# Two-layer graph convolution with residuals and normalisation over a dense adjacency

A Trainium2 kernel in raw Bass, and a series of changes to it. Each change is traced through the code, then its result is given.

The kernel runs two layers, each over eight blocks of 512 output rows, and streams the adjacency of a block as 16 units through a ring of four `raw` slots. Outside the first two units, adjacency and feature operands are split into a high and a low `f32r` half: ScalarE writes the high half, VectorE or GpSimd the low half, and TensorE adds three products per tile into `ps_main`. In block 0 the features arrive in eight chunks through the stages `acc[:, 1, :]`, `res` and `tt`, and their halves stay in `xs`; in layer 1 the scaled result of layer 0, held in `zs` and part of `xs`, takes their place. While one block accumulates, the epilogue of the block before it applies weights, bias, ReLU, residual and row normalisation, using `ps_epi`, `tt` and `res`. All ordering between engines rests on counted semaphores such as `raw_full`, `h_ready`, `l_ready`, `unit_done` and `xl_ready`.

## The inputs

The reference program's inputs, by name, type and shape:

~~~text
x: float32 [4096, 256]
adj: float32 [4096, 4096]
L0_gnn_W_neigh: float32 [256, 256]
L0_gnn_b_neigh: float32 [256]
L0_gnn_W_self: float32 [256, 256]
L0_gnn_b_self: float32 [256]
L1_gnn_W: float32 [256, 256]
L1_gnn_b: float32 [256]
~~~

## The kernel

This version passes the check below.

~~~python
import numpy as np
import concourse.bass as bass
from concourse import mybir
from contextlib import ExitStack
N = 4096
F = 256
P = 128
FH = F // P
JT = N // P
IB = 512
NB = N // IB
TB = IB // P
UJ = 2
NU = JT // UJ
UW = UJ * IB
RING = 4
XC = 4
WHOLE = XC // UJ
ZOWN = JT - TB
HB = IB // 2
HT = TB // 2
TAIL = NU - RING
WARM = 7
EPS_DEG = 1e-5
EPS_NORM = 1e-5
TINY = 1e-35
def build(nc, x_nat, xt_in, adj_in, wn_in, bn_in, ws_in, bs_in, w1_in, b1_in, out):
    f32 = mybir.dt.float32
    f32r = mybir.dt.float32r
    ALU = mybir.AluOpType
    ACT = mybir.ActivationFunctionType
    ctx = ExitStack()
    with ctx:
        def sb(name, shape, dt=f32):
            return ctx.enter_context(nc.sbuf_tensor(name, shape, dt))
        def sem(name):
            return ctx.enter_context(nc.semaphore(name))
        x1_dram = nc.dram_tensor("x1_scratch", [NB, TB, P, F], f32, kind="Internal").ap()
        xs = sb("xs", [P, JT, 2, F], f32r)
        zs = sb("zs", [P, ZOWN, 2, F], f32r)
        raw = sb("raw", [P, RING, UW])
        hi = sb("hi", [P, RING, UW], f32r)
        lo = sb("lo", [P, RING, UW], f32r)
        acc = sb("acc", [P, 2, UW])
        st_hi = sb("st_hi", [P, FH, IB], f32r)
        st_lo = sb("st_lo", [P, FH, IB], f32r)
        xt = sb("xt_sb", [P, FH, IB])
        wn = sb("wn_sb", [P, 2, FH, F], f32r)
        ws = sb("ws_sb", [P, 2, FH, F], f32r)
        w1_hi, w1_lo = xs[:, TB], xs[:, TB + 1]
        res = sb("res", [P, TB, F])
        tt = sb("tt", [P, TB, F])
        bias0 = sb("bias0", [P, F])
        bias1 = sb("bias1", [P, F])
        bias_s = sb("bias_s", [P, F])
        ones = sb("ones", [P, 1])
        marks = sb("marks", [P, 3])
        root_in = sb("root_in", [P, 2 * TB])
        root = sb("root", [P, 2 * TB])
        inv_root = sb("inv_root", [P, 2 * TB])
        newton = sb("newton", [P, 2 * TB])
        rstd = inv_root[:, 0:TB]
        pos = sb("pos", [P, TB])
        rdeg = sb("rdeg", [P, TB])
        d_all = sb("d_all", [P, JT])
        d_cur = sb("d_cur", [P, TB])
        stats = sb("stats", [P, TB, 6])
        mv = sb("mv", [P, TB, 2])
        sums = sb("sums", [P, TB])
        nmean = sb("nmean", [P, TB])
        squares = sb("squares", [P, TB])
        nmr = sb("nmr", [P, TB])
        ps_main = [ctx.enter_context(nc.psum_tensor(f"ps_main{i}", [P, FH, IB], f32)) for i in range(2)]
        ps_epi = ctx.enter_context(nc.psum_tensor("ps_epi", [P, TB, 2 * F], f32))
        raw_full = [sem(f"raw_full{s}") for s in range(RING)]
        raw_head = sem("raw_head")
        x_first_full = [sem(f"x_first_full{i}") for i in range(3)]
        warm_set = sem("warm_set")
        part_ready, whole_ready = sem("part_ready"), sem("whole_ready")
        x_full = [sem(f"x_full{s}") for s in range(2)]
        wn_full, ws_full, w1_full, bias_full = sem("wn_full"), sem("ws_full"), sem("w1_full"), sem("bias_full")
        xt_full, res_full = sem("xt_full"), sem("res_full")
        tt_stored = sem("tt_stored")
        ones_set = sem("ones_set")
        xh_ready, xl_ready, xl_ready_pool = sem("xh_ready"), sem("xl_ready"), sem("xl_ready_pool")
        wh_ready, wl_ready = sem("wh_ready"), sem("wl_ready")
        xth_ready, xtl_ready = sem("xth_ready"), sem("xtl_ready")
        h_ready, l_ready, acc_done = sem("h_ready"), sem("l_ready"), sem("acc_done")
        acc_folded = sem("acc_folded")
        unit_done = sem("unit_done")
        sth_ready, stl_ready = sem("sth_ready"), sem("stl_ready")
        rs_summed, rs_copied = sem("rs_summed"), sem("rs_copied")
        tile_done, tile_read = sem("tile_done"), sem("tile_read")
        root_ready, root_taken = sem("root_ready"), sem("root_taken")
        mean_ready, squares_ready = sem("mean_ready"), sem("squares_ready")
        norm_ready = sem("norm_ready")
        x1_ready, zh_ready, z_ready = sem("x1_ready"), sem("zh_ready"), sem("z_ready")
        half_done, y_ready = sem("half_done"), sem("y_ready")
        dve_chain = sem("dve_chain")
        block = ctx.enter_context(nc.Block())
        def slot(u):
            return u % RING
        def is_last(e):
            return isinstance(e, int) and e == NB - 1
        def is_first(b):
            return isinstance(b, int) and b == 0
        def xt_unit(b):
            return 11 if is_first(b) else 9
        def x_stage(c):
            if c == 0:
                return acc[:, 1, :].rearrange("p (t f) -> p t f", t=XC)
            return (res, tt)[c % 2][:, :, :]
        on_dve, on_pool = (1, 2, 4, 6), (3, 5, 7, 0)
        def wait_x_split(eng, c):
            if c in on_dve:
                eng.wait_ge(xl_ready, on_dve.index(c) + 1)
            else:
                eng.wait_ge(xl_ready_pool, on_pool.index(c) + 1)
        def z_tile(t, e):
            if is_last(e):
                return xs[:, t:t + 1]
            return zs[:, bass.ds(e * TB + t, 1)]
        def partial(f):
            return xt[:, f, 0:HB]
        def whole(f):
            return xt[:, f, HB:IB]
        def moving_weight(layer, part, k):
            if layer == 0:
                return wn[:, part, k, :]
            return (w1_lo if part else w1_hi)[:, k, :]
        def stationary(layer, part, jt, f):
            if layer == 0:
                return xs[:, jt, part, f * P:(f + 1) * P]
            src = zs[:, jt] if jt < ZOWN else xs[:, jt - ZOWN]
            return src[:, part, f * P:(f + 1) * P]
        def layers(eng, one_block, last_epilogue):
            for layer in range(2):
                one_block(layer, 0, 0, None if layer == 0 else (0, NB - 1))
                with eng.Fori(1, NB - 1, 2) as b:
                    one_block(layer, b, 1, (layer, b - 1))
                    one_block(layer, b + 1, 0, (layer, b))
                one_block(layer, NB - 1, 1, (layer, NB - 2))
            last_epilogue((1, NB - 1))
        @block.sync
        def _(sp):
            def load_x(c):
                if c >= 3:
                    wait_x_split(sp, c - 2)
                sp.dma_start(x_stage(c), x_nat[c]).then_inc(x_full[c % 2], 16)
            def load_weights():
                sp.dma_start(xt[:, :, 0:F], wn_in).then_inc(wn_full, 16)
                sp.dma_start(xt[:, :, F:2 * F], ws_in).then_inc(ws_full, 16)
            def load_biases():
                for dst, src in ((bias0, bn_in), (bias_s, bs_in), (bias1, b1_in)):
                    sp.dma_start(dst[:, :], src.rearrange("(a n) -> a n", a=1).to_broadcast([P, F]))\
                      .then_inc(bias_full, 16)
            def load_xt(b, u):
                if u != (11 if is_first(b) else 3):
                    return
                if is_first(b):
                    sp.wait_ge(wl_ready, 2)
                sp.dma_start(xt[:, :, :], xt_in[b]).then_inc(xt_full, 16)
            def load_residual(layer, e):
                if layer == 1:
                    sp.wait_ge(tt_stored, (NB + 1) * 16)
                rows = x_nat[e] if layer == 0 else x1_dram[e].rearrange("t p f -> p t f")
                sp.dma_start(res[:, :, :], rows).then_inc(res_full, 16)
            def one_block(layer, b, parity, epi):
                g0 = b * NU + layer * NB * NU
                for u in range(NU):
                    if epi is None and u == 0:
                        sp.dma_start(raw[:, 0, 0:IB], adj_in[0, 0, :, 0:IB]).then_inc(raw_head, 16)
                        sp.dma_start(raw[:, 0, IB:UW], adj_in[0, 0, :, IB:UW]).then_inc(raw_full[0], 16)
                        continue
                    if not (epi is None and u < RING):
                        if epi is None and u - RING < WHOLE:
                            sp.wait_ge(unit_done, u - RING + 1)
                        else:
                            sp.wait_ge(l_ready, g0 + (u - RING + 1))
                        if layer == 0 or (is_first(b) and u < RING):
                            sp.wait_ge(acc_done, g0 + (u - RING + 1))
                    sp.dma_start(raw[:, slot(u), :], adj_in[b, u]).then_inc(raw_full[slot(u)], 16)
                    if layer == 0:
                        load_xt(b, u)
                    if epi is None:
                        if u % 2 == 1 and u < NU - 1:
                            load_x((u + 1) // 2)
                        if u == 8:
                            load_weights()
                        if u == 12:
                            load_biases()
                    elif u == 2:
                        load_residual(*epi)
                        if layer == 1 and is_first(b):
                            sp.dma_start(xt[:, :, 0:F], w1_in).then_inc(w1_full, 16)
            def last_epilogue(epi):
                load_residual(*epi)
                for t in range(HT):
                    sp.wait_ge(x1_ready, (2 * NB - 1) * TB + t + 1)
                    sp.dma_start(out[NB - 1, t], tt[:, t, :]).then_inc(tt_stored, 16)
                sp.wait_ge(y_ready, 1)
                sp.dma_start(out[NB - 1, HT], tt[:, HT, :]).then_inc(tt_stored, 16)
                sp.wait_ge(tt_stored, (2 * NB + TB) * 16)
            layers(sp, one_block, last_epilogue)
        @block.gpsimd
        def _(pool):
            pool.memset(ones[:, :], 1.0).then_inc(ones_set, 1)
            pool.memset(marks[:, 0:1], 0.0).then_inc(tt_stored, 16)
            for c in on_pool:
                at = slice(c * XC, (c + 1) * XC)
                pool.wait_ge(xh_ready, c if c else JT // XC)
                pool.tensor_tensor(xs[:, at, 1, :], x_stage(c), xs[:, at, 0, :].bitcast(f32), ALU.subtract)\
                    .then_inc(xl_ready_pool, 1)
        @block.scalar
        def _(act):
            def split_hi(dst, src):
                return act.activation(dst, src, ACT.Copy)
            def prologue(b, v):
                if v == xt_unit(b):
                    act.wait_ge(xt_full, (b + 1) * 16)
                    if not is_first(b):
                        act.wait_ge(tile_done, b * TB)
                    split_hi(st_hi[:, :, :], xt[:, :, :]).then_inc(xth_ready, 1)
            def before_unit(n, parity, v):
                if v == 3:
                    act.wait_ge(unit_done, (n + 1) * NU)
                    split_hi(st_hi[:, :, :], ps_main[parity][:, :, :]).then_inc(sth_ready, 1)
            def square_tiles(n, pair):
                act.wait_ge(mean_ready, n * 2 + (pair + 1))
                for t in (2 * pair, 2 * pair + 1):
                    act.activation(ps_epi[:, t, 0:F], tt[:, t, :], ACT.Square, bias=nmean[:, t:t + 1],
                                   accum_out=squares[:, t:t + 1]).then_inc(squares_ready, 1)
            def norm_tile(n, t):
                if t == 0:
                    act.wait_ge(norm_ready, n + 1)
                act.activation(tt[:, t, :], tt[:, t, :], ACT.Identity, bias=nmr[:, t:t + 1],
                               scale=rstd[:, t:t + 1]).then_inc(x1_ready, 1)
            def z_hi(n, e, t):
                act.wait_ge(x1_ready, n * TB + (t + 1))
                act.activation(z_tile(t, e)[:, 0, 0, :], tt[:, t, :], ACT.Copy,
                               scale=d_cur[:, t:t + 1]).then_inc(zh_ready, 1)
            def after_unit(layer, e, v):
                n = e + layer * NB
                if v in (8, 10):
                    square_tiles(n, v // 2 - 4)
                if v == 11:
                    act.wait_ge(root_ready, n + 1)
                    m = 2 * TB if layer == 0 else TB
                    act.activation(root[:, 0:m], root_in[:, 0:m], ACT.Sqrt).then_inc(root_taken, 1)
                if v == 13:
                    norm_tile(n, 0)
                    norm_tile(n, 1)
                    if layer == 0:
                        z_hi(n, e, 0)
                if v == 14:
                    norm_tile(n, 2)
                    norm_tile(n, 3)
                    if layer == 0:
                        z_hi(n, e, 1)
                if v == 15:
                    if layer == 0:
                        z_hi(n, e, 2)
                        z_hi(n, e, 3)
                    act.wait_ge(x1_ready, (n + 1) * TB)
                    dst = (x1_dram if layer == 0 else out)[e]
                    act.dma_start(dst.rearrange("t p f -> p t f"), tt[:, :, :]).then_inc(tt_stored, 16)
            def one_block(layer, b, parity, epi):
                g0 = b * NU + layer * NB * NU
                k0 = b * (NU // RING) + layer * NB * (NU // RING)
                for u in range(NU):
                    if epi is None:
                        if u % 2 == 0 and u > 0:
                            c = u // 2
                            act.wait_ge(x_full[c % 2], 16 * ((c + 1) // 2))
                            split_hi(xs[:, c * XC:(c + 1) * XC, 0, :], x_stage(c)).then_inc(xh_ready, 1)
                        if u == NU - 1:
                            for full in x_first_full:
                                act.wait_ge(full, 16)
                            split_hi(xs[:, 0:XC, 0, :], x_stage(0)).then_inc(xh_ready, 1)
                        if u == 8:
                            act.wait_ge(wn_full, 16)
                            split_hi(wn[:, 0], xt[:, :, 0:F]).then_inc(wh_ready, 1)
                            act.wait_ge(ws_full, 16)
                            split_hi(ws[:, 0], xt[:, :, F:2 * F]).then_inc(wh_ready, 1)
                    else:
                        before_unit(epi[1] + epi[0] * NB, 1 - parity, u)
                        if layer == 1 and is_first(b) and u == 6:
                            act.wait_ge(w1_full, 16)
                            split_hi(w1_hi, xt[:, :, 0:F]).then_inc(wh_ready, 1)
                    if layer == 0:
                        prologue(b, u)
                    if epi is None and u < WHOLE:
                        continue
                    act.wait_ge(raw_full[slot(u)], (k0 + (u // RING + 1)) * 16)
                    if not (epi is None and u < RING):
                        act.wait_ge(unit_done, g0 + (u - RING + 1))
                    split_hi(hi[:, slot(u), :], raw[:, slot(u), :]).then_inc(h_ready, 1)
                    if epi is not None:
                        after_unit(*epi, u)
            def last_epilogue(epi):
                def stationary_hi(f):
                    act.wait_ge(half_done, f + 1)
                    split_hi(st_hi[:, f, 0:HB], ps_main[1][:, f, 0:HB]).then_inc(sth_ready, 1)
                def keep_partial(f):
                    act.wait_ge(stl_ready, 2 * NB + f)
                    act.activation(partial(f), ps_main[1][:, f, HB:IB], ACT.Copy).then_inc(part_ready, 1)
                def stationary_hi_late(f):
                    act.wait_ge(whole_ready, f + 1)
                    split_hi(st_hi[:, f, HB:IB], whole(f)).then_inc(sth_ready, 1)
                def square_root(h):
                    act.wait_ge(root_ready, 2 * NB + h)
                    at = slice(h * HT, (h + 1) * HT)
                    act.activation(root[:, at], root_in[:, at], ACT.Sqrt).then_inc(root_taken, 1)
                def normalise(h, t):
                    act.wait_ge(norm_ready, 2 * NB + h)
                    act.activation(tt[:, t, :], tt[:, t, :], ACT.Identity, bias=nmr[:, t:t + 1],
                                   scale=rstd[:, t:t + 1]).then_inc(x1_ready, 1)
                stationary_hi(0)
                stationary_hi(1)
                keep_partial(0)
                keep_partial(1)
                square_root(0)
                stationary_hi_late(0)
                stationary_hi_late(1)
                normalise(0, 0)
                normalise(0, 1)
                square_root(1)
                normalise(1, TB - 1)
                act.wait_ge(x1_ready, (2 * NB - 1) * TB + HT + 1)
                act.dma_start(out[NB - 1, TB - 1], tt[:, TB - 1, :]).then_inc(tt_stored, 16)
            for i, at in enumerate((slice(0, 1), slice(1, 2), slice(2, XC))):
                act.dma_start(x_stage(0)[:, at, :], x_nat[0, :, at, :]).then_inc(x_first_full[i], 16)
            act.wait_ge(ones_set, 1)
            act.activation(marks[:, 1:2], ones[:, :], ACT.Copy).then_inc(h_ready, WHOLE)
            layers(act, one_block, last_epilogue)
        LINKS = (2 + 2 * TB + 4, 1 + TB + 4)
        @block.vector
        def _(dve):
            links = [0, 0]
            def link(ins):
                links[0] += 1
                return ins.then_inc(dve_chain, 1)
            def linked(but=0):
                dve.wait_ge(dve_chain, links[1] + links[0] - but)
            def split_lo(dst, src, hi_part):
                return dve.tensor_tensor(dst, src, hi_part.bitcast(f32), ALU.subtract)
            def prologue(b, v, p):
                if (v, p) == (xt_unit(b), 1):
                    dve.wait_ge(xth_ready, b + 1)
                    split_lo(st_lo[:, :, :], xt[:, :, :], st_hi[:, :, :]).then_inc(xtl_ready, 1)
            def begin(layer, e):
                links[0], links[1] = 0, e * LINKS[layer] + (NB * LINKS[0] if layer else 0)
            def degrees(e, p):
                sums_of_rows = ps_epi[:, TB - 1, 0:TB]
                if p == 0:
                    dve.wait_ge(rs_summed, e + 1)
                    link(dve.tensor_scalar(rdeg[:, :], sums_of_rows, EPS_DEG, None, ALU.add))
                if p == 1:
                    dve.tensor_scalar(pos[:, :], sums_of_rows, 0.0, None, ALU.is_gt)
                    linked()
                    link(dve.reciprocal(rdeg[:, :], rdeg[:, :]))
                if p == 2:
                    dve.tensor_scalar(root_in[:, TB:2 * TB], sums_of_rows, TINY, None, ALU.max)\
                       .then_inc(rs_copied, 1)
            def scale_product(layer, n, t):
                dve.wait_ge(tile_done, n * TB + (t + 1))
                if t == 0:
                    dve.wait_ge(tt_stored, (n + 1) * 16)
                    linked()
                ins = dve.scalar_tensor_tensor(
                    out=tt[:, t, :], in0=ps_epi[:, t, 0:F], scalar=(rdeg, d_cur)[layer][:, t:t + 1],
                    in1=(bias0, bias1)[layer][:, :], op0=ALU.mult, op1=ALU.add)
                if layer == 0:
                    link(ins)
                else:
                    ins.then_inc(tile_read, 1)
            def add_self(n, t):
                linked()
                dve.tensor_tensor(tt[:, t, :], ps_epi[:, t, F:2 * F], tt[:, t, :], ALU.add)\
                   .then_inc(tile_read, 1)
            def add_residual(n, t):
                if t == 0:
                    dve.wait_ge(res_full, (n + 1) * 16)
                dve.wait_ge(tile_read, n * TB + (t + 1))
                link(dve.scalar_tensor_tensor(out=tt[:, t, :], in0=tt[:, t, :], scalar=0.0, in1=res[:, t, :],
                                              op0=ALU.max, op1=ALU.add, accum_out=sums[:, t:t + 1]))
            def negate_means(pair):
                linked()
                at = slice(2 * pair, 2 * pair + 2)
                dve.tensor_scalar(nmean[:, at], sums[:, at], -1.0 / F, None, ALU.mult).then_inc(mean_ready, 1)
            def root_argument(n):
                dve.wait_ge(squares_ready, (n + 1) * TB)
                dve.tensor_scalar(root_in[:, 0:TB], squares[:, :], 1.0 / F, EPS_NORM, ALU.mult, ALU.add)\
                   .then_inc(root_ready, 1)
            def newton_step(layer, n, step):
                m = 2 * TB if layer == 0 else TB
                r, q, a = inv_root[:, 0:m], newton[:, 0:m], root_in[:, 0:m]
                if step == 0:
                    dve.wait_ge(root_taken, n + 1)
                    link(dve.reciprocal(r, root[:, 0:m]))
                if step == 1:
                    linked()
                    link(dve.scalar_tensor_tensor(out=q, in0=a, scalar=-0.5, in1=r, op0=ALU.mult, op1=ALU.mult))
                if step == 2:
                    linked()
                    link(dve.tensor_tensor(q, q, r, ALU.mult))
                if step == 3:
                    linked()
                    link(dve.scalar_tensor_tensor(out=r, in0=q, scalar=1.5, in1=r, op0=ALU.add, op1=ALU.mult))
            def norm_scales(layer, e):
                linked()
                if layer == 0:
                    r_sum = inv_root[:, TB:2 * TB]
                    dve.tensor_tensor(d_cur[:, :], r_sum, pos[:, :], ALU.mult)
                    dve.tensor_tensor(d_all[:, bass.ds(e * TB, TB)], r_sum, pos[:, :], ALU.mult)
                dve.tensor_tensor(nmr[:, :], nmean[:, :], rstd, ALU.mult).then_inc(norm_ready, 1)
            def z_lo(n, e, t):
                dve.wait_ge(zh_ready, n * TB + (t + 1))
                z = z_tile(t, e)
                dve.scalar_tensor_tensor(out=z[:, 0, 1, :], in0=tt[:, t, :], scalar=d_cur[:, t:t + 1],
                                         in1=z[:, 0, 0, :].bitcast(f32), op0=ALU.mult,
                                         op1=ALU.subtract).then_inc(z_ready, 1)
            def epilogue(layer, e, parity, v, p):
                n = e + layer * NB
                if (v, p) == (0, 0):
                    begin(layer, e)
                if (v, p) == (0, 1) and layer == 0:
                    dve.wait_ge(acc_done, (e + 1) * NU)
                    a = acc[:, parity, :]
                    dve.tensor_tensor(a[:, 0:IB], a[:, 0:IB], a[:, IB:UW], ALU.add).then_inc(acc_folded, 1)
                if (v, p) == (3, 0):
                    dve.wait_ge(sth_ready, n + 1)
                    split_lo(st_lo[:, :, :], ps_main[parity][:, :, :], st_hi[:, :, :]).then_inc(stl_ready, 1)
                if v == 4 and layer == 0:
                    degrees(e, p)
                if (v, p) == (4, 0) and layer == 1:
                    link(dve.tensor_copy(d_cur[:, :], d_all[:, bass.ds(e * TB, TB)]))
                if 5 <= v < 5 + TB:
                    if p == 0:
                        scale_product(layer, n, v - 5)
                    if p == 1 and layer == 0:
                        add_self(n, v - 5)
                    if p == 2:
                        add_residual(n, v - 5)
                if v in (7, 9) and p == 1:
                    negate_means((v - 7) // 2)
                if (v, p) == (11, 0):
                    root_argument(n)
                if (v, p) == (11, 2):
                    newton_step(layer, n, 0)
                if v == 12:
                    newton_step(layer, n, p + 1)
                if (v, p) == (13, 0):
                    norm_scales(layer, e)
                if v == 15 and layer == 0:
                    z_lo(n, e, p)
                    if p == 2:
                        z_lo(n, e, 3)
            def one_block(layer, b, parity, epi):
                g0 = b * NU + layer * NB * NU
                def place(u, p):
                    if epi is not None:
                        epilogue(*epi, 1 - parity, u, p)
                    if layer == 0:
                        prologue(b, u, p)
                for u in range(NU):
                    if epi is None:
                        if u % 2 == 0 and u // 2 in on_dve:
                            c = u // 2
                            at = slice(c * XC, (c + 1) * XC)
                            dve.wait_ge(xh_ready, c)
                            split_lo(xs[:, at, 1, :], x_stage(c), xs[:, at, 0, :]).then_inc(xl_ready, 1)
                        if u == 8:
                            for i, (w, cols) in enumerate(((wn, slice(0, F)), (ws, slice(F, 2 * F)))):
                                dve.wait_ge(wh_ready, i + 1)
                                split_lo(w[:, 1], xt[:, :, cols], w[:, 0]).then_inc(wl_ready, 1)
                        if u == 15:
                            dve.wait_ge(bias_full, 48)
                            dve.tensor_tensor(bias0[:, :], bias0[:, :], bias_s[:, :], ALU.add)
                    elif layer == 1 and is_first(b) and u == 6:
                        dve.wait_ge(wh_ready, 3)
                        split_lo(w1_lo, xt[:, :, 0:F], w1_hi).then_inc(wl_ready, 1)
                    place(u, 0)
                    if epi is None and u < WHOLE:
                        if u == 0:
                            dve.wait_ge(raw_head, 16)
                        dve.wait_ge(raw_full[slot(u)], 16)
                    else:
                        dve.wait_ge(h_ready, g0 + (u + 1))
                        split_lo(lo[:, slot(u), :], raw[:, slot(u), :], hi[:, slot(u), :]).then_inc(l_ready, 1)
                    place(u, 1)
                    if layer == 0:
                        a = acc[:, parity, :]
                        if u == 1:
                            if epi is not None:
                                wait_x_split(dve, 0)
                            dve.tensor_tensor(a, raw[:, slot(0), :], raw[:, slot(1), :], ALU.add)\
                               .then_inc(acc_done, 2)
                        if u > 1:
                            dve.wait_ge(acc_done, g0 + u)
                            dve.tensor_tensor(a, a, raw[:, slot(u), :], ALU.add).then_inc(acc_done, 1)
                    place(u, 2)
                assert epi is None or links[0] == LINKS[epi[0]], links
            def last_epilogue(epi):
                layer, e = epi
                n = e + layer * NB
                begin(layer, e)
                link(dve.tensor_copy(d_cur[:, :], d_all[:, e * TB:(e + 1) * TB]))
                def stationary_lo(f):
                    dve.wait_ge(sth_ready, n + 1 + f)
                    split_lo(st_lo[:, f, 0:HB], ps_main[1][:, f, 0:HB], st_hi[:, f, 0:HB]).then_inc(stl_ready, 1)
                def add_partial(f):
                    dve.wait_ge(part_ready, f + 1)
                    dve.wait_ge(half_done, FH + f + 1)
                    dve.tensor_tensor(whole(f), ps_main[0][:, f, 0:HB], partial(f), ALU.add).then_inc(whole_ready, 1)
                def stationary_lo_late(f):
                    dve.wait_ge(sth_ready, n + 1 + FH + f)
                    split_lo(st_lo[:, f, HB:IB], whole(f), st_hi[:, f, HB:IB]).then_inc(stl_ready, 1)
                def statistics(t):
                    linked(but=1 if t % HT == 0 else 0)
                    link(dve.bn_stats(stats[:, t, :], tt[:, t, :]))
                def rows(h):
                    t = h * HT
                    scale_product(layer, n, t)
                    scale_product(layer, n, t + 1)
                    add_residual(n, t)
                    add_residual(n, t + 1)
                    statistics(t)
                    statistics(t + 1)
                    linked()
                    dve.bn_aggr(mv[:, t, :], stats[:, t, :])
                    link(dve.bn_aggr(mv[:, t + 1, :], stats[:, t + 1, :]))
                    linked()
                    at = slice(t, t + HT)
                    dve.tensor_scalar(root_in[:, at], mv[:, at, 1], EPS_NORM, None, ALU.add).then_inc(root_ready, 1)
                def scales(h):
                    at = slice(h * HT, (h + 1) * HT)
                    r, q, a = inv_root[:, at], newton[:, at], root_in[:, at]
                    dve.wait_ge(root_taken, 2 * NB + h)
                    link(dve.reciprocal(r, root[:, at]))
                    linked()
                    link(dve.scalar_tensor_tensor(out=q, in0=a, scalar=-0.5, in1=r, op0=ALU.mult, op1=ALU.mult))
                    linked()
                    link(dve.tensor_tensor(q, q, r, ALU.mult))
                    linked()
                    link(dve.scalar_tensor_tensor(out=r, in0=q, scalar=1.5, in1=r, op0=ALU.add, op1=ALU.mult))
                    linked()
                    dve.scalar_tensor_tensor(out=nmr[:, at], in0=mv[:, at, 0], scalar=-1.0, in1=r,
                                             op0=ALU.mult, op1=ALU.mult).then_inc(norm_ready, 1)
                stationary_lo(0)
                stationary_lo(1)
                rows(0)
                add_partial(0)
                stationary_lo_late(0)
                scales(0)
                add_partial(1)
                stationary_lo_late(1)
                rows(1)
                scales(1)
                dve.wait_ge(norm_ready, 2 * NB + 1)
                dve.tensor_scalar(tt[:, HT, :], tt[:, HT, :], rstd[:, HT:HT + 1], nmr[:, HT:HT + 1],
                                  ALU.mult, ALU.add).then_inc(y_ready, 1)
            dve.memset(xs[:, JT - 1, :, :].bitcast(f32), 0.0).then_inc(warm_set, 1)
            dve.memset(marks[:, 2:3], 0.0).then_inc(l_ready, WHOLE)
            layers(dve, one_block, last_epilogue)
        @block.tensor
        def _(pe):
            def product(ps, rows, weight):
                passes = [(st_hi, 0), (st_hi, 1), (st_lo, 0)]
                for k in range(FH):
                    for q, (st, part) in enumerate(passes):
                        last = pe.matmul(ps, st[:, k, rows], weight(part, k),
                                         start=(k == 0 and q == 0), stop=(k == FH - 1 and q == 2))
                return last
            def prologue(b, u):
                t = u - xt_unit(b)
                if 0 <= t < TB:
                    if t == 0:
                        pe.wait_ge(wl_ready, 2)
                        pe.wait_ge(xtl_ready, b + 1)
                    product(ps_epi[:, t, F:2 * F], slice(t * P, (t + 1) * P), lambda part, k: ws[:, part, k, :])
            def epilogue(layer, e, parity, u):
                n = e + layer * NB
                if u == 0 and layer == 0:
                    pe.wait_ge(acc_folded, e + 1)
                    pe.wait_ge(ones_set, 1)
                    for t in range(TB):
                        last = pe.matmul(ps_epi[:, TB - 1, t:t + 1], acc[:, parity, t * P:(t + 1) * P],
                                         ones[:, :], start=True, stop=True)
                    last.then_inc(rs_summed, 1)
                if 1 <= u < 1 + TB:
                    t = u - 1
                    if t == 0:
                        pe.wait_ge(stl_ready, n + 1)
                    if t == TB - 1 and layer == 0:
                        pe.wait_ge(rs_copied, e + 1)
                    product(ps_epi[:, t, 0:F], slice(t * P, (t + 1) * P),
                            lambda part, k: moving_weight(layer, part, k)).then_inc(tile_done, 1)
            def one_block(layer, b, parity, epi):
                g0 = b * NU + layer * NB * NU
                ps = ps_main[parity]
                ends = layer == 1 and is_last(b)
                if epi is None:
                    pe.wait_ge(warm_set, 1)
                    for _ in range(WARM):
                        pe.matmul(ps_main[1][:, 0, :], xs[:, JT - 1, 0, 0:P], xs[:, JT - 1, :, :].rearrange("p a f -> p (a f)"),
                                  start=True, stop=True)
                elif layer == 0:
                    wait_x_split(pe, 0)
                for u in range(TAIL if ends else NU):
                    if epi is None and u < WHOLE:
                        for q, f in [(q, f) for q in range(UJ) for f in range(FH)]:
                            if f == 0:
                                if u == 0:
                                    pe.wait_ge(x_first_full[q], 16)
                                    pe.wait_ge(raw_full[0] if q else raw_head, 16)
                                elif q == 0:
                                    pe.wait_ge(x_first_full[2], 16)
                                    pe.wait_ge(raw_full[slot(u)], 16)
                            jt = u * UJ + q
                            last = pe.matmul(ps[:, f, :], x_stage(0)[:, jt, f * P:(f + 1) * P],
                                             raw[:, slot(u), q * IB:(q + 1) * IB], start=(jt == 0), stop=False)
                        last.then_inc(unit_done, 1)
                        continue
                    if epi is None and u % 2 == 0:
                        wait_x_split(pe, u // 2)
                    if layer == 1 and epi[0] == 0:
                        pe.wait_ge(z_ready, UJ * (u + 1))
                    if layer == 1 and epi[0] == 1 and u == 0:
                        pe.wait_ge(wl_ready, 3)
                    pe.wait_ge(l_ready, g0 + (u + 1))
                    for f, q in [(f, q) for f in range(FH) for q in range(UJ)]:
                        jt = u * UJ + q
                        cols = slice(q * IB, (q + 1) * IB)
                        for i, (part, mov) in enumerate(((0, hi), (0, lo), (1, hi))):
                            last = pe.matmul(ps[:, f, :], stationary(layer, part, jt, f), mov[:, slot(u), cols],
                                             start=(jt == 0 and i == 0), stop=(jt == JT - 1 and i == 2))
                    last.then_inc(unit_done, 1)
                    if epi is not None:
                        epilogue(*epi, 1 - parity, u)
                    if layer == 0:
                        prologue(b, u)
            def last_epilogue(epi):
                n = 2 * NB - 1
                g0 = n * NU
                def half_unit(h, f, u):
                    if (h, f) == (0, 0):
                        pe.wait_ge(z_ready, UJ * (u + 1))
                        pe.wait_ge(l_ready, g0 + (u + 1))
                    for q in range(UJ):
                        jt = u * UJ + q
                        cols = slice(q * IB + h * HB, q * IB + (h + 1) * HB)
                        for i, (part, mov) in enumerate(((0, hi), (0, lo), (1, hi))):
                            last = pe.matmul(ps_main[1 - h][:, f, 0:HB], stationary(1, part, jt, f),
                                             mov[:, slot(u), cols], start=(h == 1 and jt == TAIL * UJ and i == 0),
                                             stop=(jt == JT - 1 and i == 2))
                    if u == NU - 1:
                        last.then_inc(half_done, 1)
                def half_product(h, k):
                    pe.wait_ge(stl_ready, n + 1 + h * FH + k)
                    for t in range(h * HT, (h + 1) * HT):
                        for q, (st, part) in enumerate(((st_hi, 0), (st_hi, 1), (st_lo, 0))):
                            last = pe.matmul(ps_epi[:, t, 0:F], st[:, k, t * P:(t + 1) * P],
                                             moving_weight(1, part, k),
                                             start=(k == 0 and q == 0), stop=(k == FH - 1 and q == 2))
                        if k == FH - 1:
                            last.then_inc(tile_done, 1)
                for f in range(FH):
                    for u in range(TAIL, NU):
                        half_unit(0, f, u)
                half_unit(1, 0, TAIL)
                half_unit(1, 0, TAIL + 1)
                half_product(0, 0)
                half_product(0, 1)
                half_unit(1, 0, TAIL + 2)
                half_unit(1, 0, TAIL + 3)
                for u in range(TAIL, NU):
                    half_unit(1, 1, u)
                half_product(1, 0)
                half_product(1, 1)
            layers(pe, one_block, last_epilogue)
def kernel(x, adj, L0_gnn_W_neigh, L0_gnn_b_neigh, L0_gnn_W_self, L0_gnn_b_self, L1_gnn_W, L1_gnn_b):
    import concourse.bacc as bacc
    from concourse.bass_utils import run_bass_kernel_spmd
    as_np = np.asarray
    x, adj = as_np(x), as_np(adj)
    def contraction_rows(w):
        return np.ascontiguousarray(w.reshape(FH, P, F).transpose(1, 0, 2))
    arrays = {
        "x_nat": np.ascontiguousarray(x.reshape(NB, TB, P, F).transpose(0, 2, 1, 3)),
        "xt": np.ascontiguousarray(x.T.reshape(FH, P, NB, IB).transpose(2, 1, 0, 3)),
        "adj_t": np.ascontiguousarray(adj.T.reshape(NU, UJ, P, NB, IB).transpose(3, 0, 2, 1, 4))
                   .reshape(NB, NU, P, UW),
        "wn": contraction_rows(as_np(L0_gnn_W_neigh).T),
        "bn": as_np(L0_gnn_b_neigh),
        "ws": contraction_rows(as_np(L0_gnn_W_self).T),
        "bs": as_np(L0_gnn_b_self),
        "w1": contraction_rows(as_np(L1_gnn_W)),
        "b1": as_np(L1_gnn_b),
    }
    nc = bacc.Bacc("TRN2", target_bir_lowering=False, num_devices=1)
    args = [nc.dram_tensor(name, a.shape, mybir.dt.from_np(a.dtype), kind="ExternalInput").ap()
            for name, a in arrays.items()]
    out = nc.dram_tensor("out", (NB, TB, P, F), mybir.dt.float32, kind="ExternalOutput").ap()
    build(nc, *args, out)
    r = run_bass_kernel_spmd(nc, [arrays], core_ids=[0])
    return r.results[0]["out"].reshape(N, F)
~~~

## The check

Each version is built for the chip and then run in the instruction-level simulator with its race detector on. The run must end, and the outputs must be finite and agree with the reference within bounds. A version can fail by a data race (a PSUM bank conflict among them), a semaphore race, a deadlock, NaN or inf, wrong values, a read of memory that it has not written, or a refusal by the build. The simulator fills memory that was never written with NaN and refuses most reads of bytes that still belong to an earlier tile.

## Change 1, to the kernel above

~~~diff
--- before.py
+++ after.py
@@ -606,7 +606,7 @@
                         pe.matmul(ps_main[1][:, 0, :], xs[:, JT - 1, 0, 0:P], xs[:, JT - 1, :, :].rearrange("p a f -> p (a f)"),
                                   start=True, stop=True)
                 elif layer == 0:
-                    wait_x_split(pe, 0)
+                    pe.wait_ge(xl_ready, JT // XC)
                 for u in range(TAIL if ends else NU):
                     if epi is None and u < WHOLE:
                         for q, f in [(q, f) for q in range(UJ) for f in range(FH)]:
~~~

The change makes the tensor engine, before each layer 0 block after the first, wait for `xl_ready` to reach `JT // XC` in place of calling `wait_x_split(pe, 0)`. Two things are to be checked: whether the increments of `xl_ready` reach the count that this wait names, and whether the low half of `xs` for chunk 0 is written before the matmuls of those blocks read it.

The vector engine's split under `if u % 2 == 0 and u // 2 in on_dve:` is the one instruction that increments `xl_ready`, and it is issued only where `epi is None`, in block 0 of layer 0. `on_dve` is `(1, 2, 4, 6)`, so the semaphore ends at 4. `JT // XC` is 32 // 4 = 8, so the tensor engine stops in front of block 1.

The other engines then run out of work. `unit_done` stays at 16, and ScalarE's unit 4 of block 1 needs 17. VectorE makes `l_ready` 20 with unit 3, then `degrees` waits for `rs_summed`, which the tensor engine increments only after unit 0. SP's unit 8 needs `l_ready` 21. No split is left to add to `xl_ready`.

Chunk 0's low half is written by GpSimd as the fourth increment of `xl_ready_pool`. The tensor engine's last wait on that semaphore asks for 3, for chunk 7, so its reads of tiles 0 to 3 in block 1 would also be unordered. The unmet count stands before those reads, and the deadlock comes first.

Verdict: it deadlocks.

Result: the version deadlocked.

~~~text
DeadlockException: Deadlock detected!
simulate(): machine quiescent with 7 timeline(s) still parked — deadlock:
  The program has branches, so an instruction said to be still to come may never run.
  Core 0: PE is stuck at I-5429 (FusedRegOps, just before kernel.py:636): xl_ready (Sem122) is 4 and must be >= 8. Everything found on this core that adds to it has run; DVE I-1849 (TensorTensor, kernel.py:346) is the last in program order.
  Core 0: SP is stuck at I-204 (EventSemaphore, just before kernel.py:182): l_ready (Sem129) is 20 and must be >= 21. DVE I-1878 (TensorTensor, kernel.py:346) adds 1 on each pass of its loop, and DVE is stuck in that loop at I-1902; 111 more instructions would add to it.
[cut]
~~~

## Change 2, to the kernel above

~~~diff
--- before.py
+++ after.py
@@ -82,7 +82,7 @@
         xt_full, res_full = sem("xt_full"), sem("res_full")
         tt_stored = sem("tt_stored")
         ones_set = sem("ones_set")
-        xh_ready, xl_ready, xl_ready_pool = sem("xh_ready"), sem("xl_ready"), sem("xl_ready_pool")
+        xh_ready, xl_ready = sem("xh_ready"), sem("xl_ready")
         wh_ready, wl_ready = sem("wh_ready"), sem("wl_ready")
         xth_ready, xtl_ready = sem("xth_ready"), sem("xtl_ready")
         h_ready, l_ready, acc_done = sem("h_ready"), sem("l_ready"), sem("acc_done")
@@ -110,12 +110,6 @@
             if c == 0:
                 return acc[:, 1, :].rearrange("p (t f) -> p t f", t=XC)
             return (res, tt)[c % 2][:, :, :]
-        on_dve, on_pool = (1, 2, 4, 6), (3, 5, 7, 0)
-        def wait_x_split(eng, c):
-            if c in on_dve:
-                eng.wait_ge(xl_ready, on_dve.index(c) + 1)
-            else:
-                eng.wait_ge(xl_ready_pool, on_pool.index(c) + 1)
         def z_tile(t, e):
             if is_last(e):
                 return xs[:, t:t + 1]
@@ -145,7 +139,7 @@
         def _(sp):
             def load_x(c):
                 if c >= 3:
-                    wait_x_split(sp, c - 2)
+                    sp.wait_ge(xl_ready, c - 2)
                 sp.dma_start(x_stage(c), x_nat[c]).then_inc(x_full[c % 2], 16)
             def load_weights():
                 sp.dma_start(xt[:, :, 0:F], wn_in).then_inc(wn_full, 16)
@@ -206,11 +200,6 @@
         def _(pool):
             pool.memset(ones[:, :], 1.0).then_inc(ones_set, 1)
             pool.memset(marks[:, 0:1], 0.0).then_inc(tt_stored, 16)
-            for c in on_pool:
-                at = slice(c * XC, (c + 1) * XC)
-                pool.wait_ge(xh_ready, c if c else JT // XC)
-                pool.tensor_tensor(xs[:, at, 1, :], x_stage(c), xs[:, at, 0, :].bitcast(f32), ALU.subtract)\
-                    .then_inc(xl_ready_pool, 1)
         @block.scalar
         def _(act):
             def split_hi(dst, src):
@@ -465,11 +454,14 @@
                         prologue(b, u, p)
                 for u in range(NU):
                     if epi is None:
-                        if u % 2 == 0 and u // 2 in on_dve:
+                        if u % 2 == 0 and u > 0:
                             c = u // 2
                             at = slice(c * XC, (c + 1) * XC)
                             dve.wait_ge(xh_ready, c)
                             split_lo(xs[:, at, 1, :], x_stage(c), xs[:, at, 0, :]).then_inc(xl_ready, 1)
+                        if u == NU - 1:
+                            dve.wait_ge(xh_ready, JT // XC)
+                            split_lo(xs[:, 0:XC, 1, :], x_stage(0), xs[:, 0:XC, 0, :]).then_inc(xl_ready, 1)
                         if u == 8:
                             for i, (w, cols) in enumerate(((wn, slice(0, F)), (ws, slice(F, 2 * F)))):
                                 dve.wait_ge(wh_ready, i + 1)
@@ -492,8 +484,6 @@
                     if layer == 0:
                         a = acc[:, parity, :]
                         if u == 1:
-                            if epi is not None:
-                                wait_x_split(dve, 0)
                             dve.tensor_tensor(a, raw[:, slot(0), :], raw[:, slot(1), :], ALU.add)\
                                .then_inc(acc_done, 2)
                         if u > 1:
@@ -606,7 +596,7 @@
                         pe.matmul(ps_main[1][:, 0, :], xs[:, JT - 1, 0, 0:P], xs[:, JT - 1, :, :].rearrange("p a f -> p (a f)"),
                                   start=True, stop=True)
                 elif layer == 0:
-                    wait_x_split(pe, 0)
+                    pe.wait_ge(xl_ready, JT // XC)
                 for u in range(TAIL if ends else NU):
                     if epi is None and u < WHOLE:
                         for q, f in [(q, f) for q in range(UJ) for f in range(FH)]:
@@ -623,7 +613,7 @@
                         last.then_inc(unit_done, 1)
                         continue
                     if epi is None and u % 2 == 0:
-                        wait_x_split(pe, u // 2)
+                        pe.wait_ge(xl_ready, u // 2)
                     if layer == 1 and epi[0] == 0:
                         pe.wait_ge(z_ready, UJ * (u + 1))
                     if layer == 1 and epi[0] == 1 and u == 0:
~~~

The change moves the low splits of chunks 3, 5, 7 and 0 from GpSimd to the vector engine and counts every split on `xl_ready`. Two things are to be checked: whether each `xl_ready` threshold in `load_x` and on the tensor engine names the chunk it guards, and whether the split reading `x_stage(0)` finishes before block 1 overwrites `acc[:, 1, :]` without `wait_x_split(dve, 0)`.

VectorE now splits chunk `c` at unit 2c for c = 1 to 7 and chunk 0 at unit 15, each adding 1 to `xl_ready`. Its queue is strict FIFO, as the Trainium skill's PSUM page states, so count k up to 7 means chunks 1 to k are split, and 8 adds chunk 0. `load_x(c)` refills the stage of chunk c - 2 and waits for c - 2; the split itself waited for `xh_ready`, so ScalarE has read that stage too. Units 2k and 2k + 1 read tiles 4k to 4k + 3, and the tensor engine waits for `u // 2` = k. Layer 0 blocks after the first wait for 8, which all eight splits reach.

The chunk 0 split reads `acc[:, 1, :]` at unit 15, ahead of that unit's accumulation on the same queue. `acc_done` gets 2 at unit 1 and 1 at each of units 2 to 15, making 16. In block 1, unit 0, VectorE waits `(e + 1) * NU` = 16 for it, so the split has finished before unit 1 writes `acc[:, 1, :]`. ScalarE's read was ordered by `xh_ready` 8.

Verdict: it passes the check.

Result: the version passed the check.

## Change 3, to the kernel above

~~~diff
--- before.py
+++ after.py
@@ -145,7 +145,7 @@
         def _(sp):
             def load_x(c):
                 if c >= 3:
-                    wait_x_split(sp, c - 2)
+                    sp.wait_ge(xl_ready, c - 2)
                 sp.dma_start(x_stage(c), x_nat[c]).then_inc(x_full[c % 2], 16)
             def load_weights():
                 sp.dma_start(xt[:, :, 0:F], wn_in).then_inc(wn_full, 16)
@@ -206,11 +206,6 @@
         def _(pool):
             pool.memset(ones[:, :], 1.0).then_inc(ones_set, 1)
             pool.memset(marks[:, 0:1], 0.0).then_inc(tt_stored, 16)
-            for c in on_pool:
-                at = slice(c * XC, (c + 1) * XC)
-                pool.wait_ge(xh_ready, c if c else JT // XC)
-                pool.tensor_tensor(xs[:, at, 1, :], x_stage(c), xs[:, at, 0, :].bitcast(f32), ALU.subtract)\
-                    .then_inc(xl_ready_pool, 1)
         @block.scalar
         def _(act):
             def split_hi(dst, src):
~~~

The change deletes GpSimd's low-split loop over `on_pool` and makes `load_x` wait for `xl_ready` to reach `c - 2`. Two things are to be checked: whether the tensor and vector engines' `wait_x_split` calls on `xl_ready_pool` have increments that satisfy them, and whether `xl_ready` reaches each `c - 2` only once the stage being reloaded is free.

The deleted loop held every increment of `xl_ready_pool`, so that semaphore stays at 0. The tensor engine still calls `wait_x_split(pe, u // 2)`, and at unit 6 chunk 3 is in `on_pool` at index 0, so it needs 1. It stops with `unit_done` at 6. ScalarE at unit 10 has chunk 5's data but needs `unit_done` 10 - 4 + 1 = 7 before it refills slot 2 of `hi`. `h_ready` therefore stays at 2 + 8 = 10, and VectorE at unit 10 waits for 11. The chain is complete: TensorE waits for a count that no instruction adds, ScalarE for TensorE, VectorE for ScalarE.

`xl_ready` counts the splits of chunks 1, 2, 4 and 6 in that order. `load_x(5)` asks for 3, which is chunk 4's split, though it reloads the stage of chunk 3. `load_x(6)` asks for 4, which is chunk 6's own split, so SP waits on the chunk that it has yet to load. That second fault withholds nothing before ScalarE's unit 12, and ScalarE and VectorE have already halted at unit 10.

Verdict: it deadlocks.

Result: the version deadlocked.

~~~text
DeadlockException: Deadlock detected!
simulate(): machine quiescent with 19 timeline(s) still parked — deadlock:
  core 0 I-1831: parked on SemWait { wait: SyncWait { sync_type: semaphore, id: 128, ant_name: Some("h_ready"), wait_mode: sem_ge_imm, wait_value: Some(11), wait_reg: None }, receive_overhead_ns: 7 }
  core 0 I-1833: parked on DeviceAcquire { device: Engine { engine: DVE, component: WAIT_STAGE }, role: OTHER, parts: DeviceParts { mask: 65535, mode: 0 } }
  core 0 I-1835: parked on DeviceAcquire { device: Engine { engine: DVE, component: WAIT_STAGE }, role: OTHER, parts: DeviceParts { mask: 65535, mode: 0 } }
  core 0 I-1837: parked on DeviceAcquire { device: Engine { engine: DVE, component: WAIT_STAGE }, role: OTHER, parts: DeviceParts { mask: 65535, mode: 0 } }
[cut]
~~~
